# A change to a kernel

A Trainium2 kernel in raw Bass. Each change is traced through the code before it is run; then its result is given, and at the end why.

## The inputs

From the reference program:

~~~python
kernel_name = 'mk_perceiver_d2_seqx_r4_5e82a1'
~~~

The reference program's inputs, by name, type and shape:

~~~text
x: float32 [32, 32, 256]
ctx_1024: float32 [32, 257, 256]
L0_xattn_W: float32 [256, 256]
L0_xattn_b: float32 [256]
L0_attn_w_attn: float32 [256, 768]
L0_attn_b_attn: float32 [768]
L0_attn_w_proj: float32 [256, 256]
L0_attn_b_proj: float32 [256]
L0_ffn_gate_w: float32 [16, 256]
L0_ffn_Wg: float32 [16, 1024, 256]
L0_ffn_Wu: float32 [16, 1024, 256]
L0_ffn_Wd: float32 [16, 256, 1024]
L0_ffn_Sg: float32 [512, 256]
L0_ffn_Su: float32 [512, 256]
L0_ffn_Sd: float32 [256, 512]
L1_xattn_Wq: float32 [256, 512]
L1_xattn_Wk: float32 [256, 512]
L1_xattn_Wv: float32 [256, 512]
L1_xattn_Wo: float32 [512, 256]
L1_xattn_bo: float32 [256]
L1_attn_Wq: float32 [256, 256]
L1_attn_Wk: float32 [256, 256]
L1_attn_Wv: float32 [256, 256]
L1_attn_Wo: float32 [256, 256]
L1_ffn_rW1: float32 [256, 512]
L1_ffn_rb1: float32 [512]
L1_ffn_rW2: float32 [512, 4]
L1_ffn_rb2: float32 [4]
L1_ffn_We1: float32 [4, 256, 1024]
L1_ffn_be1: float32 [4, 1024]
L1_ffn_We2: float32 [4, 1024, 256]
L1_ffn_be2: float32 [4, 256]
~~~

## The kernel

This version passes the check below. Parts that the changes do not touch are left out, as marked.

~~~python
from contextlib import ExitStack
import concourse.bass as bass
import numpy as np
from concourse import mybir
F32 = mybir.dt.float32
U32 = mybir.dt.uint32
ALU = mybir.AluOpType
ACT = mybir.ActivationFunctionType
AX_X = mybir.AxisListType.X
B, L, D = 32, 32, 256
NK = 257
P = 128
T = B * L
G = T // P
BG = P // L
DT = D // P
H, HD = 16, 16
HPT = P // HD
QH = P // L
NQ = H // QH
E0, I0, C0 = 16, 1024, 128
IS = 512
XH, XD = 8, 64
XI = XH * XD
E1, I1 = 4, 1024
RH = 512
HALF = T // 2
NEG = -1.0e30
EPS = 1e-5
C_ID, C_CAUSAL, C_HEAD, C_BATCH, C_INV, C_COS, C_SIN, C_TRI, C_END = np.cumsum(
    [0, P, L, HPT, BG, L, L, L, E1 * E1]).tolist()
K_B, K_BQ, K_BK, K_RB1, K_BE1, K_END = np.cumsum([0, DT, DT, DT, RH // P, E1 * I1 // P]).tolist()
R_B, R_BV, R_BP, R_BO, R_RB2, R_BE2, R_END = np.cumsum([0, D, D, D, D, E1, E1 * D]).tolist()
def sort_steps(n):
    p = 1
    while p < n:
        k = p
        while k >= 1:
            yield p, k
            k //= 2
        p *= 2
def build(nc, a, out, stop=None):
    with ExitStack() as ctx:
        def sb(name, shape, dt=F32):
            return ctx.enter_context(nc.sbuf_tensor(name, shape, dt))
        def sem(name):
            return ctx.enter_context(nc.semaphore(name))
        bank = [ctx.enter_context(nc.psum_tensor(f"bank{i}", [P, 512], F32)) for i in range(8)]
        x = sb("x", [P, G, D])
        z = sb("z", [P, G, D])
        zT = sb("zT", [P, DT, T])
        const = sb("const", [P, C_END])
        bcol = sb("bcol", [P, K_END])
        brow = sb("brow", [1, R_END])
        ones = sb("ones", [1, P])
        w_even = sb("w_even", [P, 3072 + E0 * DT])
        w_odd = sb("w_odd", [P, 4096 + 64])
        stats = sb("stats", [P, G, 6])
        mv = sb("mv", [P, G, 2])
        veps = sb("veps", [P, G])
        std = sb("std", [P, G])
        rstd = sb("rstd", [P, G])
        small = sb("small", [P, 1024])
        arena = sb("arena", [P, 35904])
        z_dram = nc.dram_tensor("z_rows", [T, D], F32)
        acc_dram = nc.dram_tensor("acc_rows", [T, D], F32)
        def area(off, *dims):
            n = int(np.prod(dims))
            v = arena[:, off:off + n]
            if len(dims) == 1:
                return v
            names = "abcdef"[:len(dims)]
            return v.rearrange(f"p ({' '.join(names)}) -> p {' '.join(names)}",
                               **{c: d for c, d in zip(names[1:], dims[1:])})
        ident = const[:, C_ID:C_ID + P]
        ln_var, ln_std, ln_z = sem("ln_var"), sem("ln_std"), sem("ln_z")
        ln_turned, ln_zT_act, ln_zT_dve = sem("ln_turned"), sem("ln_zT_act"), sem("ln_zT_dve")
        dve_chain, act_chain = sem("dve_chain"), sem("act_chain")
        loaded_x, loaded_c = sem("loaded_x"), sem("loaded_c")
        w_loaded = [sem(f"w_loaded{s}") for s in range(6)]
        x_done = sem("x_done")
        stored = sem("stored")
        tick = sb("tick", [P, 1])
        chain = {"dve": 0, "act": 0}
        def link(eng, ins):
            name, s = ("dve", dve_chain) if eng is nc.vector else ("act", act_chain)
            chain[name] += 1
            ins.then_inc(s, 1)
            eng.wait_ge(s, chain[name])
        def dve_layernorm(k):
# ... lines 91 to 102 left out
            for g in range(G):
                dve.tensor_scalar(z[:, g, :], x[:, g, :], mv[:, g, 0:1], rstd[:, g:g + 1],
                                  ALU.subtract, ALU.mult).then_inc(ln_z, 1)
            for j in (1, 3):
                dve.wait_ge(ln_turned, 4 * k + j + 1)
                dve.tensor_copy(zT[:, :, 256 * j:256 * j + 256],
                                bank[j][:, :].rearrange("p (k t) -> p k t", k=DT)).then_inc(ln_zT_dve, 1)
        def dve_end_stage(dve):
            dve.memset(tick[:, :], 0.0).then_inc(x_done, 1)
        def act_layernorm(k):
            act = nc.scalar
            act.wait_ge(ln_var, k + 1)
            act.activation(std[:, :], veps[:, :], ACT.Sqrt).then_inc(ln_std, 1)
            for j in (0, 2):
                act.wait_ge(ln_turned, 4 * k + j + 1)
                act.activation(zT[:, :, 256 * j:256 * j + 256],
                               bank[j][:, :].rearrange("p (k t) -> p k t", k=DT),
                               ACT.Copy).then_inc(ln_zT_act, 1)
        def pe_layernorm(k):
            pe = nc.tensor
            if k == 0:
                pe.wait_ge(loaded_c, 48)
            else:
                pe.wait_ge(x_done, k)
            for j in range(4):
                pe.wait_ge(ln_z, G * k + 2 * j + 2)
# ... lines 129 to 132 left out
                i.then_inc(ln_turned, 1)
            pe.wait_ge(ln_zT_act, 2 * k + 2)
            pe.wait_ge(ln_zT_dve, 2 * k + 2)
        def staggered(n, *steps):
            for t in range(n + len(steps) - 1):
                for lag, step in reversed(list(enumerate(steps))):
                    if step is not None and 0 <= t - lag < n:
                        step(t - lag)
# ... lines 141 to 146 left out
        RING_END = 10256
# ... lines 148 to 179 left out
        def sp_stage_a(sp):
            sp_context(sp, 0, a_s, a_av, (1, 1))
        def pe_stage_a(pe):
# ... lines 183 to 196 left out
            def scores(g):
                pe.wait_ge(keys_loaded[0][g % 2], 16 * (g // 2 + 1))
                if g >= 2:
                    pe.wait_ge(a_exp, g - 1)
                for b in range(BG):
                    c = g * P + b * L
                    for k in range(DT):
                        i = pe.matmul(bank[g % 2][b * L:b * L + L, 0:NK], zwT[:, k, c:c + L],
                                      ringT[g % 2][:, k, b, :], start=(k == 0), stop=(k == DT - 1))
                i.then_inc(a_s, 1)
            def turn_p(g):
                pe.wait_ge(a_edged, g + 1)
                if g >= 2:
                    pe.wait_ge(a_turned, g - 1)
                bk, p = bank[2 + g % 2], a_p[g % 2]
                pe.transpose(bk[:, 0:P], p[:, 0:P], ident)
                pe.transpose(bk[:, P:2 * P], p[:, P:2 * P], ident)
                pe.transpose(bk[0:BG, 2 * P:3 * P], a_edge[g % 2], ident).then_inc(a_turn, 1)
            def values(g):
                pe.wait_ge(a_turned, g + 1)
                pe.wait_ge(rows_loaded[0][g % 2], 32 * (g // 2 + 1))
                if g >= 2:
                    pe.wait_ge(a_norm, g - 1)
                o, pT = bank[4 + g % 2], a_pT[g % 2]
                for b in range(BG):
                    for k in range(2):
                        pe.matmul(o[b * L:b * L + L, 0:D], pT[:, k * P + b * L:k * P + b * L + L],
                                  ringN[g % 2][:, b, k, :], start=(k == 0), stop=False, skip_group_check=True)
                pe.matmul(o[:, 0:D], pT[0:BG, 2 * P:3 * P], ringL[g % 2][0:BG, 0:D],
                          start=False, stop=True, skip_group_check=True).then_inc(a_av, 1)
            def turn_att(g):
                pe.wait_ge(a_norm, g + 1)
                if g >= 1:
                    pe.wait_ge(a_attturned, g)
                pe.transpose(bank[6][:, 0:P], a_att[g % 2][:, 0:P], ident)
                pe.transpose(bank[6][:, P:2 * P], a_att[g % 2][:, P:2 * P], ident).then_inc(a_attturn, 1)
            def project(g):
                pe.wait_ge(a_attturned, g + 1)
                if g >= 1:
                    pe.wait_ge(a_x, g)
                for k in range(DT):
                    pe.matmul(bank[7][:, 0:D], a_attT[g % 2][:, k * P:k * P + P], wa_T[:, k, :],
                              start=(k == 0), stop=False)
                pe.matmul(bank[7][:, 0:D], ones[0:1, :], brow[0:1, R_B:R_B + D],
                          start=False, stop=True).then_inc(a_y, 1)
            staggered(G, scores, turn_p, values, turn_att, project)
        def act_stage_a(act):
            for j in range(4):
                act.wait_ge(a_zw, j + 1)
                m, n = j // 2, j % 2
                act.activation(zwT[:, m, n * 512:n * 512 + 512], bank[4 + j][:, :], ACT.Copy).then_inc(a_zw_out, 1)
            def exps(g):
                act.wait_ge(a_nbias, g + 1)
                if g >= 2:
                    act.wait_ge(a_turn, g - 1)
                act.activation(a_p[g % 2], bank[g % 2][:, 0:NK], ACT.Exp, bias=a_nb[:, g:g + 1],
                               accum_out=a_sum[:, g:g + 1]).then_inc(a_exp, 1)
            def turned_p(g):
                act.wait_ge(a_turn, g + 1)
                if g >= 2:
                    act.wait_ge(a_av, g - 1)
                act.activation(a_pT[g % 2][:, 0:2 * P], bank[2 + g % 2][:, 0:2 * P], ACT.Copy)
                act.activation(a_pT[g % 2][0:BG, 2 * P:3 * P], bank[2 + g % 2][0:BG, 2 * P:3 * P],
                               ACT.Copy).then_inc(a_turned, 1)
            def turned_att(g):
                act.wait_ge(a_attturn, g + 1)
                if g >= 2:
                    act.wait_ge(a_y, g - 1)
                act.activation(a_attT[g % 2], bank[6][:, 0:D], ACT.Copy).then_inc(a_attturned, 1)
            staggered(G, exps, turned_p, None, turned_att)
        def dve_stage_a(dve):
# ... lines 268 to 270 left out
            def maxima(g):
                dve.wait_ge(a_s, g + 1)
                c = slice(g, g + 1)
                link(dve, dve.tensor_reduce(a_max[:, c], bank[g % 2][:, 0:NK], AX_X, ALU.max))
                link(dve, dve.tensor_tensor(a_top[:, c], a_max[:, c], zb[:, c], ALU.add))
                dve.tensor_tensor(a_nb[:, c], zb[:, c], a_top[:, c], ALU.subtract).then_inc(a_nbias, 1)
            def edges(g):
                dve.wait_ge(a_exp, g + 1)
                dve.reciprocal(a_inv[:, g:g + 1], a_sum[:, g:g + 1])
                dve.tensor_scalar(a_edge[g % 2], const[:, C_BATCH:C_BATCH + BG], a_p[g % 2][:, NK - 1:NK], None,
                                  ALU.mult).then_inc(a_edged, 1)
            def normalize(g):
                dve.wait_ge(a_av, g + 1)
                dve.wait_ge(a_edged, g + 1)
                if g >= 2:
                    dve.wait_ge(a_attturn, g - 1)
                dve.tensor_scalar(a_att[g % 2], bank[4 + g % 2][:, 0:D], a_inv[:, g:g + 1], None,
                                  ALU.mult).then_inc(a_norm, 1)
            def residual(g):
                dve.wait_ge(a_y, g + 1)
                dve.scalar_tensor_tensor(out=x[:, g, :], in0=bank[7][:, 0:D], scalar=0.0, in1=x[:, g, :],
                                         op0=ALU.max, op1=ALU.add).then_inc(a_x, 1)
            def maxima_edges(g):
                maxima(g)
                edges(g)
# ... lines 296 to 299 left out
        S = area(24576, G, H * L)
# ... lines 301 to 309 left out
        SELF_SEMS = ("q", "qk_act", "qk_dve", "v", "v_out", "zeroed", "vx", "kx_act", "kx_dve", "roped",
# ... lines 311 to 352 left out
            def turn(g):
                pe.wait_ge(q["probs"], g + 1)
                if g >= 2:
                    pe.wait_ge(q["turned"], g - 1)
                for m in range(NQ):
                    i = pe.transpose(bank[2 + g % 2][:, m * P:m * P + P], S[:, g, m * P:m * P + P], ident)
                i.then_inc(q["turn"], 1)
# ... lines 360 to 373 left out
            def project(g):
                pe.wait_ge(q["y"], g + 1)
                if g >= 2:
                    pe.wait_ge(q["added"], g - 1)
                o = bank[6 + g % 2][:, 0:D]
                for kk in range(DT):
                    i = pe.matmul(o, yT[:, kk, g * P:g * P + P], w(3)[:, kk, :], start=(kk == 0),
                                  stop=(kk == DT - 1 and k == 4))
                if k == 1:
                    i = pe.matmul(o, ones[0:1, :], brow[0:1, R_BP:R_BP + D], start=False, stop=True)
                i.then_inc(q["proj"], 1)
            staggered(G, turn, values, project)
        def act_self(act, k):
# ... lines 387 to 396 left out
            for g in range(G):
                act.wait_ge(q["v"], g + 1)
                act.activation(vrow[:, g, :], bank[4 + g % 4][:, 0:D], ACT.Copy).then_inc(q["v_out"], 1)
            if k == 1:
                act.wait_ge(q["qk_act"], 4)
            else:
                act.wait_ge(q["roped"], 2)
            for n in range(2):
                for h in range(HPT):
                    act.activation(Kx[:, 0, n * 16:n * 16 + 16, h, :],
                                   kT[:, 0, n * 512:n * 512 + 512].rearrange("p (b j) -> p b j", j=L),
                                   ACT.Copy, scale=const[:, C_HEAD + h:C_HEAD + h + 1]).then_inc(q["kx_act"], 1)
            if k == 1:
                src, dst, carried = None, sort_a, 0
                for s, (p_, k_) in enumerate(sort_steps(L)):
                    if k_ < p_:
# ... lines 413 to 416 left out
                        u = [t.rearrange("p (r c i) -> p r c i", c=c, i=k_)[:, :, 0:c:c - 1, :] for t in (src, dst)]
                        act.activation(u[1], u[0], ACT.Copy).then_inc(q["carried"], 1)
                        carried += 1
                    src, dst = dst, (sort_b if dst is sort_a else sort_a)
# ... lines 421 to 427 left out
            def turned(g):
                act.wait_ge(q["turn"], g + 1)
                if g >= 2:
                    act.wait_ge(q["av"], g - 1)
                act.activation(pT[g % 2].rearrange("p m t -> p (m t)"), bank[2 + g % 2][:, :],
                               ACT.Copy).then_inc(q["turned"], 1)
            staggered(G, turned)
        def pool_self(pool, k):
            q = self_sems[k]
            pool.wait_ge(x_done, k)
            pool.memset(arena[:, 16384:24576], 0.0).then_inc(q["zeroed"], 1)
            pool.wait_ge(q["zeroed"], 1)
            pool.wait_ge(q["v_out"], G)
            vx = Vx.rearrange("p (g b) m h d -> p g b m h d", b=BG)
            vr = vrow.rearrange("p g (m h d) -> p g m h d", m=NQ, h=QH)
            for b in range(BG):
                for h in range(QH):
                    i = pool.tensor_copy(vx[h * L:h * L + L, :, b, :, h, :], vr[b * L:b * L + L, :, :, h, :])
            i.then_inc(q["vx"], 1)
        def dve_self(dve, k):
# ... lines 448 to 487 left out
            if k == 1:
# ... lines 489 to 493 left out
                for s, (p_, k_) in enumerate(sort_steps(L)):
                    if s:
                        dve.wait_ge(q["sorted"], 2 * s)
                        dve.wait_ge(q["carried"], carried) if carried else None
                    if k_ == p_:
                        u, v = (t.rearrange("p (r c i) -> p r c i", c=2, i=k_) for t in (src, dst))
# ... lines 500 to 533 left out
            def out_T(g):
                dve.wait_ge(q["av"], g + 1)
                dve.tensor_copy(yT[:, :, g * P:g * P + P],
                                bank[4 + g % 2][:, 0:D].rearrange("p (k t) -> p k t", k=DT)).then_inc(q["y"], 1)
            def residual(g):
                dve.wait_ge(q["proj"], g + 1)
                dve.tensor_tensor(x[:, g, :], bank[6 + g % 2][:, 0:D], x[:, g, :], ALU.add).then_inc(q["added"], 1)
            staggered(G, None, out_T, residual)
            dve.wait_ge(q["added"], G)
        def w_b(j):
            return w_odd[:, j * DT * D:(j + 1) * DT * D].rearrange("p (k n) -> p k n", k=DT)
        def w_e(j):
            return w_even[:, j * DT * D:(j + 1) * DT * D].rearrange("p (k n) -> p k n", k=DT)
# ... lines 547 to 579 left out
        N_TOP = 3 * (C0 // 8) + 2
        def sp_stage_c(sp):
            sp.wait_ge(ln_z, 3 * G)
            sp.dma_start(z_dram.rearrange("(g p) d -> p g d", p=P), z[:, :, :]).then_inc(z_stored, 16)
            for e in range(E0):
                s = e % 3
                if e == 0:
                    sp.wait_ge(x_done, 2)
                if e == 3:
                    sp.wait_ge(c_sx, G)
# ... lines 590 to 603 left out
            def shared(c):
                m, n = c // 2, c % 2
                if c >= 2:
                    pe.wait_ge(c_sh, c - 1)
                for w, o in ((c_sg, bank[c % 2]), (c_su, bank[2 + c % 2])):
                    for k in range(DT):
                        i = pe.matmul(o[:, :], w[:, k, m * P:m * P + P], zT[:, k, n * 512:n * 512 + 512],
                                      start=(k == 0), stop=(k == DT - 1))
                i.then_inc(c_sgu, 1)
# ... lines 613 to 631 left out
            def turn_x(e):
                pe.wait_ge(c_got[e // 4], 4 * 16)
                if e >= 1:
                    pe.wait_ge(c_xt_out, e)
                for k in range(DT):
                    i = pe.transpose(bank[0][:, k * P:k * P + P], c_xg[:, e, k * P:k * P + P], ident)
                i.then_inc(c_xt, 1)
# ... lines 639 to 651 left out
            def turn_h(e, c):
                pe.wait_ge(c_hm, 2 * e + c + 1)
                if e >= 1:
                    pe.wait_ge((c_hT_act, c_hT_dve)[c], e)
                if e == 0:
                    pe.wait_ge(c_sx, G)
                for m in range(4):
                    i = pe.transpose(bank[5 + c][:, m * P:m * P + P], c_h[:, c, m * P:m * P + P], ident)
                i.then_inc(c_ht, 1)
            def down(e):
                pe.wait_ge(c_hT_act, e + 1)
                pe.wait_ge(c_hT_dve, e + 1)
                if e >= 1:
                    pe.wait_ge(c_eo_out, e)
                for m in range(I0 // P):
                    i = pe.matmul(bank[7][:, 0:D], c_hT[e % 2][:, m, :], we[e % 3][2][:, m, :],
                                  start=(m == 0), stop=(m == I0 // P - 1))
                i.then_inc(c_down, 1)
# ... lines 670 to 683 left out
        def act_stage_c(act):
            act.wait_ge(c_sub, 1)
            act.activation(c_p, c_p, ACT.Exp).then_inc(c_exp, 1)
            for c in range(8):
                act.wait_ge(c_sgu, c + 1)
                if c >= 2:
                    act.wait_ge(c_sh, c - 1)
                act.activation(c_tmp[c % 2], bank[c % 2][:, :], ACT.Gelu).then_inc(c_sgel, 1)
            def x_out(e):
                act.wait_ge(c_xt, e + 1)
                if e >= 2:
                    act.wait_ge(c_gu, 2 * (e - 1))
                act.activation(c_xgT[e % 2].rearrange("p k t -> p (k t)"), bank[0][:, 0:D], ACT.Copy).then_inc(c_xt_out, 1)
            x_out(0)
            for e in range(E0):
                for c in range(2):
                    act.wait_ge(c_gu, 2 * e + c + 1)
                    act.activation(c_hg[:, c, :], bank[1 + c][:, :], ACT.Gelu).then_inc(c_gel, 1)
                if e + 1 < E0:
                    x_out(e + 1)
# ... lines 704 to 706 left out
                act.activation(c_hT[e % 2][:, 0:4, :].rearrange("p m t -> p (m t)"), bank[5][:, :],
                               ACT.Copy).then_inc(c_hT_act, 1)
        def dve_stage_c(dve):
            def picks():
                dve.wait_ge(c_topT, 1)
                dve.tensor_copy(c_idxT, bank[4][:, 144:144 + E0]).then_inc(c_pick, 1)
                dve.tensor_copy(c_valT, bank[4][:, 128:128 + E0]).then_inc(c_pick, 1)
# ... lines 714 to 717 left out
            link(dve, dve.tensor_reduce(c_m, logits, AX_X, ALU.max))
            dve.tensor_tensor(c_p, logits, m_b, ALU.subtract).then_inc(c_sub, 1)
            dve.wait_ge(c_exp, 1)
            link(dve, dve.tensor_reduce(c_r, c_p, AX_X, ALU.add))
            link(dve, dve.reciprocal(c_r, c_r))
            dve.tensor_tensor(c_p, c_p, r_b, ALU.mult).then_inc(c_prob, 1)
            def shared(c):
                dve.wait_ge(c_sgel, c + 1)
                m, n = c // 2, c % 2
                dve.tensor_tensor(c_sT[:, m, n * 512:n * 512 + 512], bank[2 + c % 2][:, :], c_tmp[c % 2],
                                  ALU.mult).then_inc(c_sh, 1)
# ... lines 729 to 759 left out
            def hidden(e, c):
                dve.wait_ge(c_gel, 2 * e + c + 1)
                if e >= 1:
                    dve.wait_ge(c_ht, 2 * e - 1 + c)
                dve.tensor_tensor(c_h[:, c, :], bank[3 + c][:, :], c_hg[:, c, :], ALU.mult).then_inc(c_hm, 1)
            def h_out(e):
                dve.wait_ge(c_ht, 2 * e + 2)
                if e >= 2:
                    dve.wait_ge(c_down, e - 1)
                dve.tensor_copy(c_hT[e % 2][:, 4:8, :].rearrange("p m t -> p (m t)"), bank[6][:, :]).then_inc(c_hT_dve, 1)
            def weigh(e):
                dve.wait_ge(c_down, e + 1)
                if e >= 2:
                    dve.wait_ge(c_added, 16 * (e - 1))
                dve.tensor_scalar(c_eo[e % 2], bank[7][:, 0:D], c_valT[:, e:e + 1], None, ALU.mult).then_inc(c_eo_out, 1)
# ... lines 775 to 783 left out
            dve.wait_ge(acc_back, 16)
        def pool_stage_c(pool):
            def gather(e):
                pool.indirect_dma_start(c_xg[:, e, :], None, z_dram[:, :], bass.IndirectOffsetOnAxis(
                    ap=c_idxT[:, e:e + 1], axis=0)).then_inc(c_got[e // 4], 16)
            pool.wait_ge(c_pick, 1)
            pool.wait_ge(z_stored, 16)
            for e in range(E0):
                gather(e)
            pool.wait_ge(acc_stored, 16)
            for e in range(E0):
                pool.wait_ge(c_eo_out, e + 1)
                if e >= 1:
                    pool.wait_ge(c_added, 16 * e)
                pool.indirect_dma_start(acc_dram[:, :], bass.IndirectOffsetOnAxis(ap=c_idxT[:, e:e + 1], axis=0),
                                        c_eo[e % 2], None, compute_op=ALU.add).then_inc(c_added, 16)
# ... lines 800 to 814 left out
        def sp_stage_d(sp):
            sp.wait_ge(x_done, 3)
            sp_context(sp, 3, d_s, d_av, (2 * BG, BG))
        def pe_stage_d(pe):
# ... lines 819 to 828 left out
            for half in range(2):
# ... lines 830 to 841 left out
                def scores(bb):
                    b = b0 + bb
                    s = (b // BG) % 2
                    if b % BG == 0:
                        pe.wait_ge(keys_loaded[3][s], 16 * (b // BG // 2 + 1))
                    for j in range(2):
                        if b >= 1:
                            pe.wait_ge(d_exp, 2 * b - 1 + j)
                        for k in range(DT):
                            i = pe.matmul(bank[j][:, 0:NK], d_qk[:, k, bb, j * P:j * P + P], ringT[s][:, k, b % BG, :],
                                          start=(k == 0), stop=(k == DT - 1))
                        i.then_inc(d_s, 1)
                def turn(bb):
                    b = b0 + bb
                    pe.wait_ge(d_norm, 2 * b + 2)
                    if b >= 1:
                        pe.wait_ge(d_turned, b)
                    for j in range(2):
                        p = d_p[b % 2][j]
                        for k in range(2):
                            pe.transpose(bank[2 + b % 2][:, k * 256 + j * P:k * 256 + j * P + P],
                                         p[:, k * P:k * P + P], ident)
                        i = pe.transpose(bank[6][0:1, j * P:j * P + P], p[:, NK - 1:NK], ident)
                    i.then_inc(d_turn, 1)
# ... lines 866 to 893 left out
                for g in range(4 * half, 4 * half + 4):
# ... lines 895 to 899 left out
                    pe.matmul(bank[g % 2][:, 0:D], ones[0:1, :], brow[0:1, R_BO:R_BO + D],
                              start=False, stop=True).then_inc(d_y, 1)
        def act_stage_d(act):
            for c in range(8):
                m, n = c % 4, c // 4
                act.wait_ge(d_qd, c + 1)
                act.activation(d_q[:, m, n * 512:n * 512 + 512], bank[4 + c % 4][:, :], ACT.Copy).then_inc(d_q_out, 1)
            for half in range(2):
                for c in range(0, 16, 2):
                    act.wait_ge(d_qkd, 16 * half + c + 1)
                    act.activation(d_qk[:, 0, :, (c // 2) * L:(c // 2) * L + L],
                                   bank[c % 4][:, :].rearrange("p (b i) -> p b i", i=L), ACT.Copy).then_inc(d_qk_act, 1)
                def exps(bb):
                    b = half * (B // 2) + bb
                    for j in range(2):
                        t = 2 * b + j
                        act.wait_ge(d_nbias, t + 1)
                        if b >= 2:
                            act.wait_ge(d_turn, b - 1)
                        act.activation(d_p[b % 2][j], bank[j][:, 0:NK], ACT.Exp, bias=d_nb[:, t:t + 1],
                                       scale=XD ** -0.5, accum_out=d_sum[:, t:t + 1]).then_inc(d_exp, 1)
                def turned(bb):
                    b = half * (B // 2) + bb
                    act.wait_ge(d_turn, b + 1)
                    if b >= 2:
                        act.wait_ge(d_av, b - 1)
                    act.activation(d_pT[b % 2].rearrange("p k r -> p (k r)"), bank[2 + b % 2][:, :], ACT.Copy)
                    act.activation(d_last[b % 2], bank[6][0:1, 0:256], ACT.Copy).then_inc(d_turned, 1)
                staggered(B // 2, exps, turned)
                for m in range(XI // P):
                    act.wait_ge(d_o, 4 * half + m + 1)
                    act.activation(d_oT[:, m, half * 512:half * 512 + 512], bank[6 + m % 2][:, :], ACT.Copy).then_inc(d_o_out, 1)
        def dve_stage_d(dve):
            for half in range(2):
# ... lines 934 to 937 left out
                def maxima(bb):
                    for j in range(2):
                        t = 2 * (half * (B // 2) + bb) + j
                        dve.wait_ge(d_s, t + 1)
                        link(dve, dve.tensor_reduce(d_mx[:, t:t + 1], bank[j][:, 0:NK], AX_X, ALU.max))
                        dve.tensor_scalar(d_nb[:, t:t + 1], d_mx[:, t:t + 1], -XD ** -0.5, None,
                                          ALU.mult).then_inc(d_nbias, 1)
                def normalize(bb):
                    b = half * (B // 2) + bb
                    dve.wait_ge(d_exp, 2 * b + 2)
                    link(dve, dve.reciprocal(d_inv[:, 2 * b:2 * b + 2], d_sum[:, 2 * b:2 * b + 2]))
                    for j in range(2):
                        p = d_p[b % 2][j]
                        dve.tensor_scalar(p, p, d_inv[:, 2 * b + j:2 * b + j + 1], None, ALU.mult).then_inc(d_norm, 1)
                def values_out(bb):
                    b = half * (B // 2) + bb
                    dve.wait_ge(d_av, b + 1)
                    dve.tensor_copy(d_aT[:, :, bb, :], bank[4 + b % 2][:, :].rearrange("p (k r) -> p k r", k=DT)).then_inc(d_a_out, 1)
                for t in range(B // 2 + 2):
                    if t >= 2:
                        values_out(t - 2)
                    if t < B // 2:
                        maxima(t)
                        normalize(t)
                for g in range(4 * half, 4 * half + 4):
                    dve.wait_ge(d_y, g + 1)
                    dve.tensor_tensor(x[:, g, :], bank[g % 2][:, 0:D], x[:, g, :], ALU.add).then_inc(d_x, 1)
            dve.wait_ge(d_x, G)
        f_w = [[area(4096 * s, DT, I1), area(4096 * s + 2048, I1 // P, D)] for s in range(2)]
        f_r1 = w_odd[:, 0:1024].rearrange("p (k n) -> p k n", k=DT)
        f_r2 = w_odd[:, 1024:1024 + RH // P * E1].rearrange("p (k n) -> p k n", k=RH // P)
        f_rh = area(8192, RH // P, T)
        f_hT = [area(12288 + 4096 * s, I1 // P, 512) for s in range(2)]
        f_p, f_rank = area(20480, G, E1), area(20512, G, E1)
        f_cw = area(20544, G, E1)
        f_gt, f_eq = area(20576, G, E1, E1), area(20704, G, E1, E1)
        f_m, f_r = small[:, 0:G], small[:, 8:16]
        f_loaded = [sem("f_loaded0"), sem("f_loaded1")]
        f_rhd, f_rh_out, f_logit, f_sub, f_exp, f_cwd, f_h, f_gel, f_y, f_x = (
            sem("f_" + n) for n in ("rh", "rh_out", "logit", "sub", "exp", "cw", "h", "gel", "y", "x"))
        NF = 2 * E1
        def sp_stage_f(sp):
            for e in range(E1):
                if e == 0:
                    sp.wait_ge(x_done, 5)
                if e >= 2:
                    sp.wait_ge(f_y, 8 * (e - 1))
                sp.dma_start(f_w[e % 2][0].rearrange("p k n -> p (k n)"), a["f_w1"][e]).then_inc(f_loaded[e % 2], 16)
                sp.dma_start(f_w[e % 2][1].rearrange("p k n -> p (k n)"), a["f_w2"][e]).then_inc(f_loaded[e % 2], 16)
        def pe_stage_f(pe):
            pe.wait_ge(w_loaded[5], 16)
            for c in range(8):
                m, n = c % 4, c // 4
                if c >= 4:
                    pe.wait_ge(f_rh_out, c - 3)
                for k in range(DT):
                    i = pe.matmul(bank[c % 4][:, :], f_r1[:, k, m * P:m * P + P],
                                  zT[:, k, n * 512:n * 512 + 512], start=(k == 0), stop=(k == DT - 1))
                i.then_inc(f_rhd, 1)
            def first(i):
                e, n = i // 2, i % 2
                if n == 0:
                    pe.wait_ge(f_loaded[e % 2], 32 * (e // 2 + 1))
                for m in range(I1 // P):
                    c = 8 * i + m
                    if c >= 4:
                        pe.wait_ge(f_gel, c - 3)
                    elif c < 4:
                        pe.wait_ge(f_rh_out, 5 + c)
                    for k in range(DT):
                        j = pe.matmul(bank[c % 4][:, :], f_w[e % 2][0][:, k, m * P:m * P + P],
                                      zT[:, k, n * 512:n * 512 + 512], start=(k == 0), stop=(k == DT - 1))
                    j.then_inc(f_h, 1)
            def logits():
                pe.wait_ge(f_rh_out, 8)
                for g in range(G):
                    o = bank[4][:, g * E1:g * E1 + E1]
                    for m in range(RH // P):
                        pe.matmul(o, f_rh[:, m, g * P:g * P + P], f_r2[:, m, :], start=(m == 0), stop=False)
                    j = pe.matmul(o, ones[0:1, :], brow[0:1, R_RB2:R_RB2 + E1], start=False, stop=True)
                j.then_inc(f_logit, 1)
            def second(i):
                e, n = i // 2, i % 2
                pe.wait_ge(f_gel, 8 * (i + 1))
                if i == 0:
                    pe.wait_ge(f_sub, 1)
                for g in range(4):
                    if i >= 1:
                        pe.wait_ge(f_x, 4 * (i - 1) + g + 1)
                    o = bank[4 + g][:, 0:D]
                    for m in range(I1 // P):
                        pe.matmul(o, f_hT[i % 2][:, m, g * P:g * P + P], f_w[e % 2][1][:, m, :], start=(m == 0), stop=False)
                    pe.matmul(o, ones[0:1, :], brow[0:1, R_BE2 + e * D:R_BE2 + (e + 1) * D],
                              start=False, stop=True).then_inc(f_y, 1)
            logits()
            first(0)
            for i in range(NF):
                if i + 1 < NF:
                    first(i + 1)
                second(i)
        def act_stage_f(act):
            for c in range(8):
                m, n = c % 4, c // 4
                act.wait_ge(f_rhd, c + 1)
                act.activation(f_rh[:, m, n * 512:n * 512 + 512], bank[c % 4][:, :], ACT.Gelu,
                               bias=bcol[:, K_RB1 + m:K_RB1 + m + 1]).then_inc(f_rh_out, 1)
            act.wait_ge(f_sub, 1)
            act.activation(f_p, f_p, ACT.Exp).then_inc(f_exp, 1)
            for i in range(NF):
                e, n = i // 2, i % 2
                if i >= 2:
                    act.wait_ge(f_y, 4 * (i - 1))
                for m in range(I1 // P):
                    act.wait_ge(f_h, 8 * i + m + 1)
                    act.activation(f_hT[i % 2][:, m, :], bank[m % 4][:, :], ACT.Gelu,
                                   bias=bcol[:, K_BE1 + e * 8 + m:K_BE1 + e * 8 + m + 1]).then_inc(f_gel, 1)
        def dve_stage_f(dve):
            dve.wait_ge(f_logit, 1)
            lg = bank[4][:, 0:G * E1].rearrange("p (g e) -> p g e", g=G)
            m_b, r_b = (t[:, :, None].broadcast_to([P, G, E1]) for t in (f_m, f_r))
            link(dve, dve.tensor_reduce(f_m, lg, AX_X, ALU.max))
            dve.tensor_tensor(f_p, lg, m_b, ALU.subtract).then_inc(f_sub, 1)
            dve.wait_ge(f_exp, 1)
            link(dve, dve.tensor_reduce(f_r, f_p, AX_X, ALU.add))
            link(dve, dve.reciprocal(f_r, f_r))
            link(dve, dve.tensor_tensor(f_p, f_p, r_b, ALU.mult))
            other = f_p[:, :, None, :].broadcast_to([P, G, E1, E1])
            own = f_p[:, :, :, None].broadcast_to([P, G, E1, E1])
            tri = const[:, None, C_TRI:C_TRI + E1 * E1].broadcast_to([P, G, E1 * E1])
            dve.tensor_tensor(f_gt, other, own, ALU.is_gt)
            link(dve, dve.tensor_tensor(f_eq, other, own, ALU.is_equal))
            eq, gt = (t.rearrange("p g e f -> p g (e f)") for t in (f_eq, f_gt))
            link(dve, dve.tensor_tensor(eq, eq, tri, ALU.mult))
            link(dve, dve.tensor_tensor(gt, gt, eq, ALU.add))
            link(dve, dve.tensor_reduce(f_rank, f_gt, AX_X, ALU.add))
            dve.scalar_tensor_tensor(out=f_cw, in0=f_rank, scalar=2.0, in1=f_p, op0=ALU.is_lt,
                                     op1=ALU.mult).then_inc(f_cwd, 1)
            dve.wait_ge(f_cwd, 1)
            for i in range(NF):
                e, n = i // 2, i % 2
                for g in range(4):
                    dve.wait_ge(f_y, 4 * i + g + 1)
                    if e:
                        dve.wait_ge(f_x, 4 * (i - 2) + g + 1)
                    xs = x[:, 4 * n + g, :]
                    dve.scalar_tensor_tensor(out=xs, in0=bank[4 + g][:, 0:D], scalar=f_cw[:, 4 * n + g, e:e + 1],
                                             in1=xs, op0=ALU.mult, op1=ALU.add).then_inc(f_x, 1)
        block = ctx.enter_context(nc.Block())
        last = 5 if stop is None else stop
        @block.sync
        def _(sp):
            sp.dma_start(x[:, :, :], a["x"].rearrange("(g p) d -> p g d", p=P)).then_inc(loaded_x, 16)
            sp.dma_start(const[:, :], a["const"]).then_inc(loaded_c, 16)
            sp.dma_start(bcol[:, :], a["bcol"]).then_inc(loaded_c, 16)
            sp.dma_start(brow[:, :], a["brow"]).then_inc(loaded_c, 16)
            def weights(k):
                w = w_odd if k % 2 else w_even
                if k >= 2:
                    sp.wait_ge(x_done, k - 1)
                v = a[f"w{k}"]
                sp.dma_start(w[:, 0:v.shape[1]], v).then_inc(w_loaded[k], 16)
            weights(0)
            weights(1)
            sp_stage_a(sp)
            for k, stage in ((2, sp_stage_c), (3, sp_stage_d), (4, None), (5, sp_stage_f)):
# ... lines 1103 to 1105 left out
                if stage:
                    stage(sp)
            sp.wait_ge(x_done, last + 1)
            sp.dma_start(out.rearrange("(g p) d -> p g d", p=P), x[:, :, :]).then_inc(stored, 16)
            sp.wait_ge(stored, 16)
        stages = range(last + 1)
        @block.tensor
        def _(pe):
            for k in stages:
                pe_layernorm(k)
                (pe_stage_a, lambda e: pe_self(e, 1, w_b), pe_stage_c, pe_stage_d,
                 lambda e: pe_self(e, 4, w_e), pe_stage_f)[k](pe)
        @block.scalar
        def _(act):
            for k in stages:
                act_layernorm(k)
                (act_stage_a, lambda e: act_self(e, 1), act_stage_c, act_stage_d,
                 lambda e: act_self(e, 4), act_stage_f)[k](act)
        @block.vector
        def _(dve):
            dve.memset(ones[:, :], 1.0)
            for k in stages:
                dve_layernorm(k)
                (dve_stage_a, lambda e: dve_self(e, 1), dve_stage_c, dve_stage_d,
                 lambda e: dve_self(e, 4), dve_stage_f)[k](dve)
                if k == 5:
                    dve.wait_ge(f_x, 4 * NF)
                dve_end_stage(dve)
        @block.gpsimd
        def _(pool):
            if last >= 1:
                pool_self(pool, 1)
            if last >= 2:
                pool_stage_c(pool)
            if last >= 4:
                pool_self(pool, 4)
def constants():
    p = np.arange(P)
    c = np.zeros((P, C_END), np.float32)
    c[:, C_ID:C_ID + P] = np.eye(P)
    c[:, C_CAUSAL:C_CAUSAL + L] = np.where(np.arange(L)[None] <= (p % L)[:, None], 0.0, NEG)
    c[:, C_HEAD:C_HEAD + HPT] = (p // HD)[:, None] == np.arange(HPT)[None]
    c[:, C_BATCH:C_BATCH + BG] = (p // L)[:, None] == np.arange(BG)[None]
    c[:, C_INV:C_INV + L] = (1.0 / np.arange(1, L + 1))[None]
    exponent = np.arange(HD // 2, dtype=np.float32) * np.float32(2.0 / HD)
    inv_freq = np.float32(10000.0) ** (-exponent)
    angles = inv_freq[(p % HD) // 2][:, None] * np.arange(L, dtype=np.float32)[None]
    c[:, C_COS:C_COS + L] = np.cos(angles)
    c[:, C_SIN:C_SIN + L] = np.sin(angles) * np.where(p % 2 == 0, -1.0, 1.0)[:, None]
    e = np.arange(E1)
    c[:, C_TRI:C_TRI + E1 * E1] = (e[None, :] < e[:, None]).reshape(1, -1)
    return c
def tiled(w):
    k, n = w.shape
    return w.reshape(k // P, P, n).transpose(1, 0, 2).reshape(P, -1)
# ... lines 1161 to 1191 left out
def kernel(**inputs):
    import concourse.bacc as bacc
    from concourse.bass_utils import run_bass_kernel_spmd
    arrays = lay_out({k: np.asarray(t) for k, t in inputs.items()})
    nc = bacc.Bacc("TRN2", target_bir_lowering=False, num_devices=1)
    ins = {k: nc.dram_tensor(f"in_{k}", t.shape, mybir.dt.from_np(t.dtype), kind="ExternalInput").ap()
           for k, t in arrays.items()}
    out = nc.dram_tensor("out", [T, D], F32, kind="ExternalOutput").ap()
    build(nc, ins, out)
    r = run_bass_kernel_spmd(nc, [{f"in_{k}": t for k, t in arrays.items()}], core_ids=[0])
    return r.results[0]["out"].reshape(B, L, D)
~~~

## The check

Each version is built for the chip and then run in the instruction-level simulator with its race detector on. The run must end, and the outputs must be finite and agree with the reference within bounds. A version can fail by a data race, a semaphore race, a deadlock, NaN or inf, wrong values, a read of memory that it has not written, or a refusal by the build. The simulator fills memory that was never written with NaN and refuses most reads of bytes that still belong to an earlier tile.

## Change 1, to the kernel above

~~~diff
--- before.py
+++ after.py
@@ -3,6 +3,7 @@
 import numpy as np
 from concourse import mybir
 F32 = mybir.dt.float32
+F32R = mybir.dt.float32r
 U32 = mybir.dt.uint32
 ALU = mybir.AluOpType
 ACT = mybir.ActivationFunctionType
@@ -61,17 +62,28 @@
         std = sb("std", [P, G])
         rstd = sb("rstd", [P, G])
         small = sb("small", [P, 1024])
+        arena_at = nc.sbuf_base
         arena = sb("arena", [P, 35904])
         z_dram = nc.dram_tensor("z_rows", [T, D], F32)
         acc_dram = nc.dram_tensor("acc_rows", [T, D], F32)
-        def area(off, *dims):
-            n = int(np.prod(dims))
-            v = arena[:, off:off + n]
+        def shaped(v, dims):
             if len(dims) == 1:
                 return v
             names = "abcdef"[:len(dims)]
             return v.rearrange(f"p ({' '.join(names)}) -> p {' '.join(names)}",
                                **{c: d for c, d in zip(names[1:], dims[1:])})
+        def area(off, *dims):
+            return shaped(arena[:, off:off + int(np.prod(dims))], dims)
+        def rounded(name, off, *dims):
+            n = int(np.prod(dims))
+            t = nc.alloc_sbuf_tensor_at(name, [P, n], F32R, offset=arena_at + 4 * off)
+            return shaped(t[:, :], dims)
+        def split(name, off, *dims):
+            return rounded(name + "_hi", off, *dims), rounded(name + "_lo", off + int(np.prod(dims)), *dims)
+        def matmul3(pe, o, lhsT, rhs, at_l, at_r, start, stop):
+            for n, (i, j) in enumerate(((0, 0), (0, 1), (1, 0))):
+                r = pe.matmul(o, lhsT[i][at_l], rhs[j][at_r], start=(start and n == 0), stop=(stop and n == 2))
+            return r
         ident = const[:, C_ID:C_ID + P]
         ln_var, ln_std, ln_z = sem("ln_var"), sem("ln_std"), sem("ln_z")
         ln_turned, ln_zT_act, ln_zT_dve = sem("ln_turned"), sem("ln_zT_act"), sem("ln_zT_dve")
@@ -963,27 +975,42 @@
                     dve.wait_ge(d_y, g + 1)
                     dve.tensor_tensor(x[:, g, :], bank[g % 2][:, 0:D], x[:, g, :], ALU.add).then_inc(d_x, 1)
             dve.wait_ge(d_x, G)
-        f_w = [[area(4096 * s, DT, I1), area(4096 * s + 2048, I1 // P, D)] for s in range(2)]
+        f_z = split("f_z", 0, DT, T)
+        f_w1 = split("f_w1", 4096, DT, I1)
+        f_w2 = split("f_w2", 8192, I1 // P, D)
+        f_hT = [split(f"f_hT{s}", 12288 + 8192 * s, I1 // P, 512) for s in range(2)]
+        f_raw1, f_raw2 = area(28672, DT, I1), area(30720, I1 // P, D)
+        f_tmp = [area(32768 + 512 * s, 512) for s in range(2)]
         f_r1 = w_odd[:, 0:1024].rearrange("p (k n) -> p k n", k=DT)
         f_r2 = w_odd[:, 1024:1024 + RH // P * E1].rearrange("p (k n) -> p k n", k=RH // P)
-        f_rh = area(8192, RH // P, T)
-        f_hT = [area(12288 + 4096 * s, I1 // P, 512) for s in range(2)]
-        f_p, f_rank = area(20480, G, E1), area(20512, G, E1)
-        f_cw = area(20544, G, E1)
-        f_gt, f_eq = area(20576, G, E1, E1), area(20704, G, E1, E1)
+        f_rh = area(24576, RH // P, T)
+        f_p, f_rank = area(33792, G, E1), area(33824, G, E1)
+        f_cw = area(33856, G, E1)
+        f_gt, f_eq = area(33888, G, E1, E1), area(34016, G, E1, E1)
         f_m, f_r = small[:, 0:G], small[:, 8:16]
-        f_loaded = [sem("f_loaded0"), sem("f_loaded1")]
-        f_rhd, f_rh_out, f_logit, f_sub, f_exp, f_cwd, f_h, f_gel, f_y, f_x = (
-            sem("f_" + n) for n in ("rh", "rh_out", "logit", "sub", "exp", "cw", "h", "gel", "y", "x"))
+        f_loaded = [sem("f_loaded_w1"), sem("f_loaded_w2")]
+        f_split = [sem("f_split_w1"), sem("f_split_w2")]
+        (f_rhd, f_rh_out, f_logit, f_sub, f_exp, f_cwd, f_h, f_gel, f_y, f_x, f_z_hi, f_z_lo, f_hi, f_lo) = (
+            sem("f_" + n) for n in ("rh", "rh_out", "logit", "sub", "exp", "cw", "h", "gel", "y", "x",
+                                    "z_hi", "z_lo", "hi", "lo"))
         NF = 2 * E1
         def sp_stage_f(sp):
             for e in range(E1):
-                if e == 0:
-                    sp.wait_ge(x_done, 5)
-                if e >= 2:
-                    sp.wait_ge(f_y, 8 * (e - 1))
-                sp.dma_start(f_w[e % 2][0].rearrange("p k n -> p (k n)"), a["f_w1"][e]).then_inc(f_loaded[e % 2], 16)
-                sp.dma_start(f_w[e % 2][1].rearrange("p k n -> p (k n)"), a["f_w2"][e]).then_inc(f_loaded[e % 2], 16)
+                for j, (raw, name) in enumerate(((f_raw1, "f_w1"), (f_raw2, "f_w2"))):
+                    if e == 0 and j == 0:
+                        sp.wait_ge(x_done, 5)
+                    if e >= 1:
+                        sp.wait_ge(f_split[j], 2 * e)
+                    sp.dma_start(raw.rearrange("p k n -> p (k n)"), a[name][e]).then_inc(f_loaded[j], 16)
+        def pool_stage_f(pool):
+            for e in range(E1):
+                for j, (raw, (hi, lo)) in enumerate(((f_raw1, f_w1), (f_raw2, f_w2))):
+                    pool.wait_ge(f_loaded[j], 16 * (e + 1))
+                    if e >= 1:
+                        pool.wait_ge(*((f_h, 16 * e), (f_y, 8 * e))[j])
+                    pool.tensor_copy(hi, raw).then_inc(f_split[j], 1)
+                    pool.wait_ge(f_split[j], 2 * e + 1)
+                    pool.tensor_tensor(lo, raw, hi.bitcast(F32), ALU.subtract).then_inc(f_split[j], 1)
         def pe_stage_f(pe):
             pe.wait_ge(w_loaded[5], 16)
             for c in range(8):
@@ -997,16 +1024,19 @@
             def first(i):
                 e, n = i // 2, i % 2
                 if n == 0:
-                    pe.wait_ge(f_loaded[e % 2], 32 * (e // 2 + 1))
+                    pe.wait_ge(f_split[0], 2 * (e + 1))
                 for m in range(I1 // P):
                     c = 8 * i + m
                     if c >= 4:
                         pe.wait_ge(f_gel, c - 3)
-                    elif c < 4:
+                    else:
                         pe.wait_ge(f_rh_out, 5 + c)
+                    if c == 0:
+                        pe.wait_ge(f_z_hi, 2)
+                        pe.wait_ge(f_z_lo, 2)
                     for k in range(DT):
-                        j = pe.matmul(bank[c % 4][:, :], f_w[e % 2][0][:, k, m * P:m * P + P],
-                                      zT[:, k, n * 512:n * 512 + 512], start=(k == 0), stop=(k == DT - 1))
+                        j = matmul3(pe, bank[c % 4][:, :], f_w1, f_z, (slice(None), k, slice(m * P, m * P + P)),
+                                    (slice(None), k, slice(n * 512, n * 512 + 512)), k == 0, k == DT - 1)
                     j.then_inc(f_h, 1)
             def logits():
                 pe.wait_ge(f_rh_out, 8)
@@ -1018,7 +1048,9 @@
                 j.then_inc(f_logit, 1)
             def second(i):
                 e, n = i // 2, i % 2
-                pe.wait_ge(f_gel, 8 * (i + 1))
+                pe.wait_ge(f_lo, 8 * (i + 1))
+                if n == 0:
+                    pe.wait_ge(f_split[1], 2 * (e + 1))
                 if i == 0:
                     pe.wait_ge(f_sub, 1)
                 for g in range(4):
@@ -1026,16 +1058,20 @@
                         pe.wait_ge(f_x, 4 * (i - 1) + g + 1)
                     o = bank[4 + g][:, 0:D]
                     for m in range(I1 // P):
-                        pe.matmul(o, f_hT[i % 2][:, m, g * P:g * P + P], f_w[e % 2][1][:, m, :], start=(m == 0), stop=False)
+                        matmul3(pe, o, f_hT[i % 2], f_w2, (slice(None), m, slice(g * P, g * P + P)),
+                                (slice(None), m), m == 0, False)
                     pe.matmul(o, ones[0:1, :], brow[0:1, R_BE2 + e * D:R_BE2 + (e + 1) * D],
                               start=False, stop=True).then_inc(f_y, 1)
             logits()
-            first(0)
-            for i in range(NF):
-                if i + 1 < NF:
-                    first(i + 1)
-                second(i)
+            for e in range(E1):
+                first(2 * e)
+                first(2 * e + 1)
+                second(2 * e)
+                second(2 * e + 1)
         def act_stage_f(act):
+            for n in range(2):
+                act.activation(f_z[0][:, :, n * 512:n * 512 + 512], zT[:, :, n * 512:n * 512 + 512],
+                               ACT.Copy).then_inc(f_z_hi, 1)
             for c in range(8):
                 m, n = c % 4, c // 4
                 act.wait_ge(f_rhd, c + 1)
@@ -1043,15 +1079,19 @@
                                bias=bcol[:, K_RB1 + m:K_RB1 + m + 1]).then_inc(f_rh_out, 1)
             act.wait_ge(f_sub, 1)
             act.activation(f_p, f_p, ACT.Exp).then_inc(f_exp, 1)
-            for i in range(NF):
-                e, n = i // 2, i % 2
-                if i >= 2:
-                    act.wait_ge(f_y, 4 * (i - 1))
-                for m in range(I1 // P):
-                    act.wait_ge(f_h, 8 * i + m + 1)
-                    act.activation(f_hT[i % 2][:, m, :], bank[m % 4][:, :], ACT.Gelu,
-                                   bias=bcol[:, K_BE1 + e * 8 + m:K_BE1 + e * 8 + m + 1]).then_inc(f_gel, 1)
+            for c in range(8 * NF):
+                e, m = c // 16, c % 8
+                act.wait_ge(f_h, c + 1)
+                if c >= 2:
+                    act.wait_ge(f_lo, c - 1)
+                act.activation(f_tmp[c % 2], bank[c % 4][:, :], ACT.Gelu,
+                               bias=bcol[:, K_BE1 + e * 8 + m:K_BE1 + e * 8 + m + 1]).then_inc(f_gel, 1)
         def dve_stage_f(dve):
+            for n in range(2):
+                dve.wait_ge(f_z_hi, n + 1)
+                c = slice(n * 512, n * 512 + 512)
+                dve.tensor_tensor(f_z[1][:, :, c], zT[:, :, c], f_z[0][:, :, c].bitcast(F32),
+                                  ALU.subtract).then_inc(f_z_lo, 1)
             dve.wait_ge(f_logit, 1)
             lg = bank[4][:, 0:G * E1].rearrange("p (g e) -> p g e", g=G)
             m_b, r_b = (t[:, :, None].broadcast_to([P, G, E1]) for t in (f_m, f_r))
@@ -1073,7 +1113,17 @@
             dve.scalar_tensor_tensor(out=f_cw, in0=f_rank, scalar=2.0, in1=f_p, op0=ALU.is_lt,
                                      op1=ALU.mult).then_inc(f_cwd, 1)
             dve.wait_ge(f_cwd, 1)
-            for i in range(NF):
+            def parts(i):
+                for m in range(I1 // P):
+                    c = 8 * i + m
+                    dve.wait_ge(f_gel, c + 1)
+                    if m == 0 and i >= 2:
+                        dve.wait_ge(f_y, 4 * (i - 1))
+                    hi, lo = (t[:, m, :] for t in f_hT[i % 2])
+                    dve.tensor_copy(hi, f_tmp[c % 2]).then_inc(f_hi, 1)
+                    dve.wait_ge(f_hi, c + 1)
+                    dve.tensor_tensor(lo, f_tmp[c % 2], hi.bitcast(F32), ALU.subtract).then_inc(f_lo, 1)
+            def residual(i):
                 e, n = i // 2, i % 2
                 for g in range(4):
                     dve.wait_ge(f_y, 4 * i + g + 1)
@@ -1082,6 +1132,11 @@
                     xs = x[:, 4 * n + g, :]
                     dve.scalar_tensor_tensor(out=xs, in0=bank[4 + g][:, 0:D], scalar=f_cw[:, 4 * n + g, e:e + 1],
                                              in1=xs, op0=ALU.mult, op1=ALU.add).then_inc(f_x, 1)
+            for e in range(E1):
+                parts(2 * e)
+                parts(2 * e + 1)
+                residual(2 * e)
+                residual(2 * e + 1)
         block = ctx.enter_context(nc.Block())
         last = 5 if stop is None else stop
         @block.sync
@@ -1139,6 +1194,8 @@
                 pool_stage_c(pool)
             if last >= 4:
                 pool_self(pool, 4)
+            if last >= 5:
+                pool_stage_f(pool)
 def constants():
     p = np.arange(P)
     c = np.zeros((P, C_END), np.float32)
~~~

### Trace

1. Hunks, in order.
- `F32R` is added as a dtype.
- `arena_at = nc.sbuf_base` is read just before `arena`; `rounded` and `split` place F32R tensors at byte `arena_at + 4 * off`, aliasing the arena; `matmul3` issues hi·hi, hi·lo, lo·hi.
- New layout, in elements: `f_z` 0..4096, `f_w1` 4096..8192, `f_w2` 8192..12288, `f_hT` 12288..20480 and 20480..28672, raws 28672..32768, `f_tmp` 32768..33792, `f_rh` 24576..28672, small areas 33792..34144. New semaphores `f_split`, `f_z_hi`, `f_z_lo`, `f_hi`, `f_lo`.
- `sp_stage_f` loads single raw buffers; `pool_stage_f` splits them.
- `first` and `second` use `matmul3`; the order becomes first, first, second, second per expert.
- `act_stage_f` opens with two copies of `zT` into `f_z[0]`; Gelu goes to `f_tmp`.
- `dve_stage_f` opens with two subtractions reading `zT`; `parts` splits `f_tmp`.
- The Pool stream gains `pool_stage_f`.

2. Space. The highest element is 34016 + 128 = 34144, under 35904. The aliases add no growth beyond the arena. Whether `nc.sbuf_base` is exactly the arena's start is builder behaviour; the Trainium skill does not say. Offsets are multiples of 4 bytes, so element alignment holds.

3. New read of `zT` on ScalarE. In stage 5 `zT` is written in four column blocks. `act_layernorm` writes j = 0 and 2 (columns 0:256, 512:768) with `.then_inc(ln_zT_act, 1)`. `dve_layernorm` writes j = 1 and 3 (256:512, 768:1024) with `.then_inc(ln_zT_dve, 1)`. In the passing code only PE reads `zT` in stage f, after `pe.wait_ge(ln_zT_act, 2 * k + 2)` and `pe.wait_ge(ln_zT_dve, 2 * k + 2)`, both 12 for k = 5.

4. Does anything hold the new copies? The ACT stream for k = 5 runs: wait `ln_var` 6, Sqrt, wait `ln_turned` 21, copy j = 0, wait `ln_turned` 23, copy j = 2, then directly `act.activation(f_z[0][:, :, n * 512:n * 512 + 512], zT[:, :, n * 512:n * 512 + 512], ACT.Copy)` with no wait.
- n = 0 reads columns 0:512, which include 256:512. DVE writes those after `ln_turned` ≥ 22. ACT has seen 23, which says the PE transposes finished, not that the DVE copy finished. PE waits on `ln_zT_dve` only after its last `ln_turned` increment, so no chain passes through PE.
- n = 1 reads 512:1024, which include 768:1024. DVE writes those after `ln_turned` ≥ 24, a value ACT never waits for. The read can come before the DVE copy starts.
- Columns 512:768 are ACT's own write, two instructions earlier, with no wait on `ln_zT_act`.
`act_layernorm` is printed whole, and it holds no wait on `ln_zT_dve`. The cross-engine write and read are unordered on every schedule. `zT` holds stage 4's values there, so the bytes are stale but finite and written under the same name: a race, not an unwritten read.

5. The DVE read of `zT`. `dve.wait_ge(f_z_hi, n + 1)` precedes `dve.tensor_tensor(f_z[1]..., zT..., f_z[0]...)`. ACT's blocks are completed ahead of the copy only as far as ACT's queue retires them; DVE's own j = 1, 3 copies have no wait on `ln_zT_dve`. The Trainium skill, "VectorE: DVE Perf Modes", warns that a same-engine read after write is not made safe by the drain. A second gap, met after step 4's.

6. Write of `f_z[0]` over arena 0..2048. Earlier users are stage 4 areas, declared in lines left out. ACT has passed `ln_var` 6, raised by DVE after `dve_end_stage` of stage 4, so stage 4 has largely drained; the exact areas are not printed and no finding is drawn.

7. `f_rh` against `f_hT[1]`. `f_hT1_hi` is 20480..24576 and `f_hT1_lo` is 24576..28672, the same bytes as `f_rh`. `logits` reads `f_rh` and ends with `f_logit`. `parts(1)` writes that `lo` after `dve.wait_ge(f_logit, 1)` earlier in the DVE stream. Matmuls complete in program order, so all reads are done. Closed by that wait.

8. SP and Pool. e = 0: SP waits `x_done` 5, loads both raws; `f_loaded[j]` reaches 16. Pool waits 16, copies (`f_split[j]` 1), waits 1, subtracts (2). e = 1: SP waits `f_split[j]` ≥ 2, then reloads; one DMA per semaphore is in flight. Pool waits `f_loaded` 32 and `f_h` 16 (all of first(0), first(1)) before overwriting `f_w1`, and `f_y` 8 (second(0), second(1)) before `f_w2`. e = 3: SP waits 6, Pool waits 64, `f_h` 48, `f_y` 24; `f_split` ends at 8, which `first(6)` and `second(6)` need. Counts match.

9. Cycle test. PE: first(0) needs `f_split[0]` 2, `f_z_hi` 2, `f_z_lo` 2. At c = 4 it needs `f_gel` 1; ACT needs `f_sub`, given by DVE after `f_logit`, raised before first(0). ACT c = 2 needs `f_lo` 1; DVE reaches `parts(0)` after `f_cwd`. `parts(1)` finishes with `f_lo` 16, second(0) needs 8, second(1) needs 16 and `f_x` 1..4 from `residual(0)`, which needs `f_y` 1..4. first(2) needs `f_split[0]` 4: Pool has `f_h` 16 already. second(2) needs `f_split[1]` 4, which needs `f_y` 8, already raised. `parts(2)` waits `f_y` 4, `parts(3)` waits 8, `parts(7)` waits 24. All reachable; no deadlock.

10. `f_tmp` and banks. ACT c writes `f_tmp[c % 2]` after `f_lo` ≥ c − 1, the subtraction of c − 2, which itself followed `f_hi`. Bank `c % 4` is rewritten after `f_gel` c − 3, the read of c − 4. Bias index: c = 16 gives e = 1, m = 0, equal to first(2). Banks 4..7 keep `f_x` and `f_sub` guards.

11. Accumulation. In `second` the closing fp32 bias matmul accumulates with `start=False`. The lo·lo term is dropped, a second-order error.

12. Operand legality. ACT, DVE and Pool write F32R SBUF tensors; Pool touches no PSUM; the DMAs land in F32 raws, so none casts on the SP queue. Whether the build accepts F32R outputs on each engine, a `bitcast`, or an fp32 matmul in a group of F32R matmuls, the Trainium skill does not say, and no verdict rests on it.

13. Weighing. A refusal by the build would come first, but no printed line shows one. The counts close, the alias of `f_rh` is guarded, and no cycle forms. The unguarded ScalarE reads of `zT` columns 256:512 and 768:1024 against the VectorE copies of `dve_layernorm(5)` are unordered on every schedule and are the first new instructions of ScalarE's stage f. The forecast is a data race on `zT`.

Verdict before the run: it fails with a data race (chance of passing: 5 in 100).

### Result

The version failed with a data race.

~~~text
RaceCondition: Single-core race (core 0)
READ(zT) without proper synchronization with prior op WRITE(zT) which is Activation instruction #384, but this READ is only synchronized with Activation instructions through #383.
Prior Instruction I-5235 : ACT Activation wait:S[ln_turned]>=21 out=[dt.float32@zT_set:[[2048, 128], [1024, 2], [1, 256]]] in=[dt.float32@bank0_set:[[512, 128], [1, 512]], 0, 1, 0] func=ActivationFunctionType.Copy  update:S[ln_zT_act]++1
Current Instruction I-5238 : ACT Activation out=[dt.float32r@f_z_hi_49_set:[[2048, 128], [1024, 2], [1, 512]]] in=[dt.float32@zT_set:[[2048, 128], [1024, 2], [1, 512]], 0, 1, 0] func=ActivationFunctionType.Copy  update:S[f_z_hi]++1
~~~

## Trying a fix

Step 4 found it. The WRITE, I-5235 (`ln_turned` >= 21), is ScalarE's own j = 0 copy of columns 0:256, read unwaited by I-5238. A repair can supply `ln_zT_act` 12 and `ln_zT_dve` 12 before the copies, and `ln_zT_dve` 12 for step 5's gap.

~~~diff
--- before.py
+++ after.py
@@ -1070,4 +1070,6 @@
                 second(2 * e + 1)
         def act_stage_f(act):
+            act.wait_ge(ln_zT_act, 12)
+            act.wait_ge(ln_zT_dve, 12)
             for n in range(2):
                 act.activation(f_z[0][:, :, n * 512:n * 512 + 512], zT[:, :, n * 512:n * 512 + 512],
@@ -1088,4 +1090,5 @@
                                bias=bcol[:, K_BE1 + e * 8 + m:K_BE1 + e * 8 + m + 1]).then_inc(f_gel, 1)
         def dve_stage_f(dve):
+            dve.wait_ge(ln_zT_dve, 12)
             for n in range(2):
                 dve.wait_ge(f_z_hi, n + 1)
~~~

Each semaphore gains two per layer norm, so 12 means that all four blocks of stage 5 have landed. The two `f_z` copies then follow both writers, and the VectorE subtractions follow through `f_z_hi` and their own wait. All 12 increments precede these waits without needing stage f, so no cycle forms. What remains is what the early stop hid: the aliased placement from `arena_at`, or the accuracy of the three-product sums. Both look sound on the printed lines. Chance of passing: 82 in 100.

The patched version passed the check.

The run confirms that the two ScalarE waits and the VectorE wait together clear the fault, though no chip ran the patched version. This is a cure. No wait was tested alone. By the code, `f_z_hi` already follows ScalarE's wait for `ln_zT_dve` 12, so VectorE's own wait adds no order. The 12 asked for is more than the n = 0 copy needs: both semaphores at 11 would do for it. No other printed place needs mending.

## Why change 1 failed

The deciding rule comes from the message: queue order on ScalarE alone does not synchronize a read with an earlier write; a semaphore wait, directly or through another engine, or an explicit drain must cover that write's completion. PE's waits at the end of `pe_layernorm` protected the former readers, which were matmuls.

A chip is exposed: the Trainium skill, "Trainium Architecture — The Big Picture", says engines synchronize only through semaphores, so the n = 1 copy can read stage 4's values in 768:1024. Harm from the named pair alone is not settled.

The trace in hindsight. Step 4 decided the case, but step 13 ranked the cross-engine pair first; the simulator stopped at ScalarE's own write of columns 0:256, which step 4 never listed (it noted the missing `ln_zT_act` wait only for 512:768). The cross-engine race is real by the code. Step 5's second gap closes with step 4's, since `f_z_hi` then follows `ln_zT_dve` 12; the patched version also waits there directly. Step 6 rested on left-out lines. The doubt of step 12 is settled for the build, which accepted the aliases and F32R operands; on step 2 the passing run shows only that the placement did no harm in the check, not that `nc.sbuf_base` is exactly the arena's start.

To carry over. When a change gives a buffer a new reading engine, list every writer of the columns read, that engine's own earlier writes included, and check that the new reader is ordered after each writer's completion by a semaphore, directly or through another engine's wait, or, for that engine's own writes, by an explicit drain. Waits held by the old reader do not cover the new one unless the new one is itself ordered after them.
